# A change to a kernel

A Trainium2 kernel in raw Bass. Each change is traced through the code before it is run; then its result is given, and at the end why.

## The inputs

The reference program's inputs, by name, type and shape:

~~~text
x: float32 [4096, 128]
adj: float32 [4096, 4096]
L0_gnn_kernel: float32 [128, 128]
L0_gnn_bias: float32 [128]
L0_gnn_beta: float32 [4096]
L0_ffn_Wr: float32 [128, 64]
L0_ffn_br: float32 [64]
L0_ffn_W1: float32 [64, 128, 256]
L0_ffn_b1: float32 [64, 256]
L0_ffn_W2: float32 [64, 256, 128]
L0_ffn_b2: float32 [64, 128]
~~~

## The kernel

This version passes the check below. Parts that the changes do not touch are left out, as marked.

~~~python
from contextlib import ExitStack
import numpy as np
import concourse.bass as bass
from concourse import mybir
ALU = mybir.AluOpType
ACT = mybir.ActivationFunctionType
AX_X = mybir.AxisListType.X
F32 = mybir.dt.float32
F32R = mybir.dt.float32r
BF16 = mybir.dt.bfloat16
I32 = mybir.dt.int32
U32 = mybir.dt.uint32
P = 128
N = 4096
D = 128
H = 256
E = 64
K = 2
EPS = 1e-5
HC = H // P
TILES = N // P
GT = 4
NT = 2 * GT
GN = GT * P
GROUPS = N // GN
CJ = 4
CHUNKS = TILES // CJ
ROW = D + 4
ANSWER = D
PAD_DMAS = 8
PAD_RUN = 8
PAD_BLOCKS = P // PAD_RUN // PAD_DMAS
PADS = ((0, 0, 1, 0, 1, 0, 0, 1), (0, 1, 0, 1, 1, 1, 1, 0))
EXPERT_ROWS = N
NO_ANSWER = 1 << 20
SKIP = 1 << 21
B1_COL = H + HC * D
B2_COL = B1_COL + HC
WCOLS = B2_COL + 1
QUAD = 4
SLOTS = 8
SP_SLOTS = 4
BUFS, DEEP = 2, 4
EARLY = 2 * SLOTS
REST_CAP = N * K // P + E
OCTETS = (EARLY + REST_CAP) // SLOTS
SPLIT = 7
FIRST_SPLITS = (5, 6)
PARTS = 3
RING = 5
BATCHES = ((4, 4), (8, 4), (12, 8), (20, 8), (28, 4), (0, 4))
X_BEFORE = (1, 3, 4, 6)
OUT_CH = 4
OUT_STEPS = TILES // OUT_CH
def batch_of(j):
    return next(b for b, (first, count) in enumerate(BATCHES) if first <= j < first + count)
def half_made(b):
    return sum(count // 2 for _, count in BATCHES[:b])
def dve_half(b):
    first, count = BATCHES[b]
    return range(first, first + count // 2)
def act_half(b):
    first, count = BATCHES[b]
    return range(first + count // 2, first + count)
def z_made(j):
    b = batch_of(j)
    if j in dve_half(b):
        return "dve", half_made(b) + j - dve_half(b)[0] + 1
    return "act", half_made(b) + j - act_half(b)[0] + 1
def chunk_order(g):
    return [k for k in range(CHUNKS) if k != g] + [g]
def chunk_no(g, k):
    return g * CHUNKS + k
def is_split(g, k):
    return k < SPLIT if g > 0 else k in FIRST_SPLITS
def split_no(g, k):
    return len(FIRST_SPLITS) + (g - 1) * SPLIT + k if g > 0 else FIRST_SPLITS.index(k)
def chunk_of_split(m):
    if m < len(FIRST_SPLITS):
        return chunk_no(0, FIRST_SPLITS[m])
    m -= len(FIRST_SPLITS)
    return chunk_no(m // SPLIT + 1, m % SPLIT)
def slot_of(g, k):
    return chunk_no(g, k) % RING
def landed(g, k):
    return 16 * (chunk_no(g, k) // RING + 1)
def all_scattered(g):
    return (g // 2 + 1) * GT * K * 16
def lone_wait(eng, semaphore, value, passed):
    eng.wait_ge(semaphore, value)
    eng.sem_inc(passed, 1)
class Steps:
    def __init__(self, eng, sem):
        self.eng, self.sem, self.n = eng, sem, 0
    def after(self, instruction):
        instruction.then_inc(self.sem, 1)
        self.n += 1
        self.eng.wait_ge(self.sem, self.n)
def program(nc, x, adj_t, gnn_w, gnn_b, beta, wr, br, w_pack, out):
    rows = nc.dram_tensor("dispatched_rows", [E * EXPERT_ROWS, ROW], F32).ap()
    y_tok = nc.dram_tensor("expert_answers", [N * K, D], F32).ap()
    with ExitStack() as ctx:
        def sb(name, shape, dt=F32):
            return ctx.enter_context(nc.sbuf_tensor(name, shape, dt))
        def sem(name):
            return ctx.enter_context(nc.semaphore(name))
        def psum(name, cols):
            return ctx.enter_context(nc.psum_tensor(name, [P, cols], F32))
# ... lines 109 to 117 left out
        wrow_ps = spare_bank
        early_ps = spare_bank
        xt_ps = [rank_bank, spare_bank]
        up_ps = agg_ps
# ... lines 122 to 132 left out
        gnn_b_sb = sb("gnn_b_sb", [P, D])
        wr_sb = sb("wr_sb", [P, E])
        br_sb = sb("br_sb", [P, E])
        beta_sb = sb("beta_sb", [P, TILES])
        ident = sb("ident", [P, P])
        last_row = sb("last_row", [P, P])
        before = sb("before", [P, P], BF16)
        ones_b = sb("ones_b", [P, P], BF16)
        ones_f = sb("ones_f", [P, P])
        iota_e = sb("iota_e", [P, E])
        iota_back = sb("iota_back", [P, 1])
        iota_part = sb("iota_part", [P, 1])
        answer_tab = sb("answer_tab", [P, TILES, K])
        eps_sb = sb("eps_sb", [P, 1])
        pad_rows = sb("pad_rows", [P, PAD_RUN * ROW])
        stats = sb("stats", [P, NT, 6])
        mv = sb("mv", [P, NT, 2])
        stats0 = sb("stats0", [P, 2, NT, 6])
        mv0 = sb("mv0", [P, TILES, 2])
# ... lines 152 to 175 left out
        spare = sb("spare", [P, E])
# ... lines 177 to 182 left out
        own_spare = sb("own_spare", [P, E])
        in_use, expert, first, latest, wanted, taken_row, start_row, again = (
            sb(name, [P, 1])[:] for name in ("in_use", "expert", "first", "latest", "wanted", "taken_row", "start_row", "again"))
# ... lines 186 to 192 left out
        handled = sb("handled", [P, E])
        own_handled = sb("own_handled", [P, E])
        held = sb("held", [P, 1])[:]
        base = sb("base", [P, 1])[:]
# ... lines 197 to 199 left out
        def in_ring(cols, pattern, **sizes):
            nonlocal taken
            taken += cols
            assert taken <= RING * CJ * GN
            return ring[:, taken - cols:taken].rearrange(pattern, **sizes)
        w_sb = in_ring(SLOTS * WCOLS, "p (s c) -> p s c", s=SLOTS)
# ... lines 206 to 248 left out
        rank_done = sem("rank_done")
        diff_ready = sem("diff_ready")
        ex_ready = sem("ex_ready")
        slots_ready = sem("slots_ready")
        scattered = [sem(f"scattered{b}") for b in range(2)]
        early_total_done = sem("early_total_done")
        early_list_ready = sem("early_list_ready")
        early_list_turned = sem("early_list_turned")
        early_table_ready = sem("early_table_ready")
        total_done = sem("total_done")
        list_ready = sem("list_ready")
        list_turned = sem("list_turned")
        table_ready = sem("table_ready")
        skip_ready = sem("skip_ready")
        tile_in = [sem(f"tile_in{s}") for s in range(SLOTS)]
        x_turned = sem("x_turned")
        xt_ready = sem("xt_ready")
        up_done = sem("up_done")
        h_ready = sem("h_ready")
# ... lines 268 to 275 left out
        def quads_in_use(eng):
            return eng.value_load(table[1:2, 0:1], min_val=REST_CAP // 2 // QUAD, max_val=(EARLY + REST_CAP) // QUAD)
        def load_starts(engine, starts, first, tiles):
            return nc.values_load_multi_w_load_instructions(
                starts[0:1, bass.ds(first, tiles)], engines=[engine], min_val=0, max_val=E * EXPERT_ROWS - P)[1]
        def wait_scattered_before_last(eng):
            eng.wait_ge(scattered[GROUPS % 2], all_scattered(GROUPS - 2))
            eng.wait_ge(scattered[(GROUPS - 1) % 2], all_scattered(GROUPS - 3))
        def wait_all_scattered(eng):
            eng.wait_ge(scattered[GROUPS % 2], all_scattered(GROUPS - 2))
            eng.wait_ge(scattered[(GROUPS - 1) % 2], all_scattered(GROUPS - 1))
        def load_weights(eng, start, s):
            eng.dma_start(w_sb[:, s], w_pack[bass.ds(start // EXPERT_ROWS, 1)].rearrange("a p c -> (a p) c")).then_inc(tile_in[s], 16)
        def load_rows(eng, start, s):
            eng.dma_start(xin[:, s], rows[bass.ds(start, P), :]).then_inc(tile_in[s], 16)
        def load_tile(eng, start, s):
            load_weights(eng, start, s)
            load_rows(eng, start, s)
        def ahead(eng, turn, half, quads, steps):
            start, end = half * QUAD, half * QUAD + QUAD
            alike = end - max(distance for distance, _ in steps)
            def run(tiles, with_next):
                for s in tiles:
                    for distance, step in steps:
                        n = s + distance
                        if n < end or with_next:
                            if n < SLOTS:
                                step(turn, n)
                            else:
                                step(turn + 1, n - SLOTS)
# ... lines 306 to 313 left out
        SP, ACTIVATION = mybir.EngineType.SP, mybir.EngineType.Activation
        def group(g):
            return slice(g * GT, g * GT + GT)
        block = ctx.enter_context(nc.Block())
        @block.sync
        def _(sp):
            x_tiles = x.rearrange("(p t) f -> p t f", p=P)
            def load_x(b):
                first, count = BATCHES[b]
                sp.dma_start(x_sb[:, first:first + count], x_tiles[:, first:first + count]).then_inc(x_in[b], 16)
            load_x(0)
            def load_chunk(g, k):
                before_n = chunk_no(g, k) - RING
                if before_n >= 0:
                    before_g, before_k = before_n // CHUNKS, before_n % CHUNKS
                    if is_split(before_g, before_k):
                        sp.wait_ge(lo_ready, split_no(before_g, before_k) + 1)
                    else:
                        sp.wait_ge(chunk_used, before_n + 1)
                s = slot_of(g, k)
                sp.dma_start(adj_sb[:, s], adj_t[g, chunk_order(g)[k]]).then_inc(adj_in[s], 16)
            for k in range(CHUNKS):
                load_chunk(0, k)
# ... lines 337 to 339 left out
                if k == 1:
                    sp.wait_ge(bias_zero, 1)
                    sp.dma_start(gnn_w_sb[:], gnn_w).then_inc(params_in, 16)
                    sp.dma_start(beta_sb[:], beta).then_inc(params_in, 16)
                    sp.dma_start(gnn_b_sb[P - 1:P, :], gnn_b.partition_broadcast(1)).then_inc(params_in, 16)
                    sp.dma_start(wr_sb[:], wr).then_inc(params_in, 16)
                    sp.dma_start(br_sb[:], br.partition_broadcast(P)).then_inc(params_in, 16)
            sp.wait_ge(consts, 1)
            blocks = rows.rearrange("(e s r) c -> e s (r c)", e=E, r=PAD_RUN)
            padded = 0
            for g in range(1, GROUPS):
                for k in range(CHUNKS):
                    load_chunk(g, k)
                    for _ in range(PADS[g - 1][k] if g <= len(PADS) else 0):
                        start = padded // PAD_BLOCKS % 2 * E
                        sp.dma_start(blocks[:, padded:padded + PAD_BLOCKS],
                                     pad_rows[start:start + E, None, :].to_broadcast([E, PAD_BLOCKS, PAD_RUN * ROW])).then_inc(prefilled, 16)
                        padded += PAD_BLOCKS
            assert padded == P // PAD_RUN
            def next_tile(start, turn, s):
                sp.wait_ge(down_done, turn * SLOTS + (s + 1 + DEEP))
                load_tile(sp, start, s)
            sp.wait_ge(early_table_ready, 1)
            starts = load_starts(SP, early_table, 0, SP_SLOTS)
            for s in range(SP_SLOTS):
                load_weights(sp, starts[s], s)
            wait_scattered_before_last(sp)
            for s in range(SP_SLOTS):
                load_rows(sp, starts[s], s)
            starts = load_starts(SP, early_table, SLOTS, SP_SLOTS)
            for s in range(SP_SLOTS):
                next_tile(starts[s], 0, s)
            sp.wait_ge(table_ready, 1)
            quads = quads_in_use(sp)
            wait_all_scattered(sp)
            with sp.Fori(1, OCTETS - 1) as turn:
                with sp.If(turn * 2 + 2 < quads):
                    starts = load_starts(SP, table, turn * SLOTS + (SLOTS - EARLY), SP_SLOTS)
                    for s in range(QUAD):
                        next_tile(starts[s], turn, s)
                    with sp.If(turn * 2 + 3 < quads):
                        for s in range(QUAD, SP_SLOTS):
                            next_tile(starts[s], turn, s)
            for s in range(SLOTS):
                sp.wait_ge(y_out[s], ((quads + (1 if s < QUAD else 0)) // 2) * 16)
            answers = y_tok.rearrange("(p t k) f -> p t k f", p=P, k=K)
            for c in range(OUT_STEPS):
                sp.dma_start(y_in[:, c * OUT_CH:(c + 1) * OUT_CH], answers[:, c * OUT_CH:(c + 1) * OUT_CH]).then_inc(y_back[c], 16)
            for c in range(OUT_STEPS):
                sp.wait_ge(o_ready, c + 1)
                sp.dma_start(out.rearrange("(p t) f -> p t f", p=P)[:, c * OUT_CH:(c + 1) * OUT_CH],
                             x_sb[:, c * OUT_CH:(c + 1) * OUT_CH]).then_inc(stored, 16)
            sp.wait_ge(stored, 16 * OUT_STEPS)
        @block.gpsimd
        def _(pool):
# ... lines 395 to 398 left out
            pool.memset(gnn_b_sb[:], 0.0).then_inc(bias_zero, 1)
            pool.memset(ident[:], 0.0)
            pool.memset(last_row[:], 0.0)
            pool.memset(before[:], 0.0)
            pool.memset(ones_f[:], 1.0)
            pool.memset(seen[:], 0.0)
            own.after(pool.memset(payload[:, :, :, :, ANSWER + 1:ROW], 0.0))
            pool.affine_select(out=ident[:], in_=ident[:], compare_op=ALU.not_equal, fill=1.0, base=0,
                               pattern=[[-1, P]], channel_multiplier=1)
            pool.affine_select(out=last_row[:], in_=last_row[:], compare_op=ALU.not_equal, fill=1.0, base=1 - P,
                               pattern=[[0, P]], channel_multiplier=1)
            pool.affine_select(out=before[:], in_=before[:], compare_op=ALU.is_ge, fill=1.0, base=0,
                               pattern=[[-1, P]], channel_multiplier=1)
            pool.iota(iota_e[:], [[1, E]], base=0, channel_multiplier=0, allow_small_or_imprecise_dtypes=True)
            pool.iota(iota_back[:], [[0, 1]], base=-P, channel_multiplier=1, allow_small_or_imprecise_dtypes=True)
            pool.iota(iota_part[:], [[0, 1]], base=0, channel_multiplier=1, allow_small_or_imprecise_dtypes=True)
            pool.iota(answer_tab[:], [[K, TILES], [1, K]], base=0, channel_multiplier=TILES * K,
                      allow_small_or_imprecise_dtypes=True)
            own.after(pool.memset(pad_rows[:], 0.0))
            pool.memset(pad_rows[:].rearrange("p (r c) -> p r c", r=PAD_RUN)[:, :, ANSWER:ANSWER + 1], float(NO_ANSWER))
            own.after(pool.tensor_copy(gnn_wd[:, D:D + 1], last_row[:, 0:1]))
            pool.sem_inc(consts, 1)
            def low_z(b):
                first, count = BATCHES[b]
                pool.wait_ge(z_hi_ready, b + 1)
                for t in range(first, first + count, GT):
                    quad = slice(t, t + GT)
                    pool.tensor_tensor(z_lo[:, quad, :], z_sb[:, quad, :], z_hi[:, quad, :].bitcast(F32),
                                       ALU.subtract).then_inc(z_lo_ready, 1)
            for b in range(len(BATCHES)):
                low_z(b)
            def dispatch(g):
# ... lines 431 to 444 left out
                for t in range(GT):
                    for k in range(K):
                        pool.indirect_dma_start(rows, bass.IndirectOffsetOnAxis(ap=slot[:, b, t, k:k + 1], axis=0),
                                                payload[:, b, t, k, :], None).then_inc(scattered[b], 16)
            for g in range(GROUPS):
                dispatch(g)
            pool.wait_ge(table_ready, 1)
            quads = quads_in_use(pool)
            with pool.Fori(0, OCTETS) as turn:
                for half in range(2):
                    with pool.If(turn * 2 + half < quads):
                        for s in range(half * QUAD, half * QUAD + QUAD):
                            lone_wait(pool, y_ready, turn * SLOTS + (s + 1 + DEEP), passed)
                            pool.indirect_dma_start(y_tok, bass.IndirectOffsetOnAxis(ap=ans[:, s:s + 1], axis=0),
                                                    y_sb[:, s, :], None, bounds_check=N * K - 1,
                                                    oob_is_err=False).then_inc(y_out[s], 16)
        @block.scalar
        def _(act):
# ... lines 463 to 465 left out
            def root_z(b):
                first, count = BATCHES[b]
                act.wait_ge(var0, b + 1)
                nc.scalar.activation(root0[:, first:first + count], mv0[:, first:first + count, 1], ACT.Sqrt,
                                     bias=eps_sb[:]).then_inc(std0, 1)
            def make_z(b):
                act.wait_ge(shift0, b + 1)
                for t in act_half(b):
                    nc.scalar.activation(z_sb[:, t, 0:D - 1], x_sb[:, t, 0:D - 1], ACT.Identity,
                                         bias=shift0_sb[:, t:t + 1], scale=rstd0[:, t:t + 1]).then_inc(z_by_act, 1)
            def high_z(b):
                first, count = BATCHES[b]
                act.wait_ge(z_by_act, half_made(b + 1))
                act.wait_ge(z_by_dve, half_made(b + 1))
                nc.scalar.copy(z_hi[:, first:first + count, :], z_sb[:, first:first + count, :]).then_inc(z_hi_ready, 1)
            root_z(0)
            for b in range(len(BATCHES)):
# ... lines 483 to 486 left out
            def round_chunk(g, k):
                if g == GROUPS:
                    return
                act.wait_ge(adj_in[slot_of(g, k)], landed(g, k))
                m = split_no(g, k)
                if m >= PARTS:
                    act.wait_ge(chunk_used, chunk_of_split(m - PARTS) + 1)
                nc.scalar.copy(high[:, m % PARTS], adj_sb[:, slot_of(g, k)]).then_inc(hi_ready, 1)
            def copy_agg(g):
                act.wait_ge(chunk_used, (g + 1) * CHUNKS)
                nc.scalar.copy(agg_sb[:], agg_ps[g % 2][:]).then_inc(agg_copied, 1)
            def root(g):
                act.wait_ge(var1, g + 1)
                nc.scalar.activation(std[:, 0:GT], mv[:, 0:GT, 1], ACT.Sqrt, bias=eps_sb[:]).then_inc(std1, 1)
            def normalise(g):
                act.wait_ge(shift_ready, g + 1)
                if g >= 2:
                    act.wait_ge(scattered[g % 2], all_scattered(g - 2))
                for t in range(GT):
                    last = nc.scalar.activation(payload[:, g % 2, t, :, 0:D],
                                                x_sb[:, g * GT + t:g * GT + t + 1, :].to_broadcast([P, K, D]), ACT.Identity,
                                                bias=shift[:, t:t + 1], scale=rstd[:, t:t + 1])
                last.then_inc(z1_ready, 1)
            def copy_z1t(g):
                act.wait_ge(z1_turned, g + 1)
                nc.scalar.copy(z1t[:], turn_ps[:]).then_inc(z1t_ready, 1)
            for k in FIRST_SPLITS:
                round_chunk(0, k)
            for k in range(PARTS):
                round_chunk(1, k)
            for g in range(1, GROUPS):
                copy_agg(g - 1)
                round_chunk(g, 3)
                root(g - 1)
                round_chunk(g, 4)
                normalise(g - 1)
                round_chunk(g, 5)
                copy_z1t(g - 1)
                round_chunk(g, 6)
                for k in range(PARTS):
                    round_chunk(g + 1, k)
            copy_agg(GROUPS - 1)
            root(GROUPS - 1)
            normalise(GROUPS - 1)
            copy_z1t(GROUPS - 1)
            act.wait_ge(early_list_turned, 1)
            nc.scalar.copy(early_table[:], early_ps[0:1, E:E + EARLY]).then_inc(early_table_ready, 1)
            act.wait_ge(early_table_ready, 1)
            starts = load_starts(ACTIVATION, early_table, SP_SLOTS, SLOTS - SP_SLOTS)
            for s in range(SP_SLOTS, SLOTS):
                load_weights(act, starts[s - SP_SLOTS], s)
            wait_scattered_before_last(act)
            for s in range(SP_SLOTS, SLOTS):
                load_rows(act, starts[s - SP_SLOTS], s)
            act.wait_ge(diff_ready, 1)
            nc.scalar.activation(ex[:], diff[:], ACT.Exp).then_inc(ex_ready, 1)
            act.sem_inc(y_ready, DEEP)
            def copy_y(turn, s):
                act.wait_ge(down_done, turn * SLOTS + (s + 1 + DEEP))
                nc.scalar.copy(y_sb[:, s, :], down_ps[s % DEEP][:, 0:D]).then_inc(y_ready, 1)
            starts = load_starts(ACTIVATION, early_table, SLOTS + SP_SLOTS, SLOTS - SP_SLOTS)
            for s in range(SLOTS):
                copy_y(0, s)
                if s >= SP_SLOTS:
                    load_tile(act, starts[s - SP_SLOTS], s)
            act.wait_ge(table_ready, 1)
            quads = quads_in_use(act)
            wait_all_scattered(act)
            def copy_octet(turn):
                for half in range(2):
                    with act.If(turn * 2 + half < quads):
                        for s in range(half * QUAD, half * QUAD + QUAD):
                            copy_y(turn, s)
            with act.Fori(1, OCTETS - 1) as turn:
                with act.If(turn * 2 + 3 < quads):
                    starts = load_starts(ACTIVATION, table, turn * SLOTS + (SLOTS + SP_SLOTS - EARLY), SLOTS - SP_SLOTS)
                    for s in range(SLOTS):
                        copy_y(turn, s)
# ... lines 565 to 576 left out
        def _(dve):
            own = Steps(dve, dve_own)
            v = nc.vector
            def spread_x(b):
                first, count = BATCHES[b]
                dve.wait_ge(x_in[b], 16)
                for t in range(count):
                    last = v.bn_stats(stats0[:, b % 2, t, :], x_sb[:, first + t, :])
                own.after(last)
                for t in range(count):
                    last = v.bn_aggr(mv0[:, first + t, :], stats0[:, b % 2, t, :])
                last.then_inc(var0, 1)
            def make_z(b):
                first, count = BATCHES[b]
                tiles = slice(first, first + count)
                dve.wait_ge(std0, b + 1)
                own.after(v.reciprocal(rstd0[:, tiles], root0[:, tiles]))
                v.scalar_tensor_tensor(out=shift0_sb[:, tiles], in0=mv0[:, tiles, 0], scalar=-1.0, in1=rstd0[:, tiles],
                                       op0=ALU.mult, op1=ALU.mult).then_inc(shift0, 1)
                for t in dve_half(b):
                    v.tensor_scalar(z_sb[:, t, 0:D - 1], x_sb[:, t, 0:D - 1], mv0[:, t, 0:1], rstd0[:, t:t + 1],
                                    ALU.subtract, ALU.mult).then_inc(z_by_dve, 1)
            spread_x(0)
            for b in range(len(BATCHES)):
# ... lines 601 to 603 left out
            def low_part(g, k):
                if g == GROUPS:
                    return
                m = split_no(g, k)
                dve.wait_ge(hi_ready, m + 1)
                v.tensor_tensor(low[:, m % PARTS], adj_sb[:, slot_of(g, k)], high[:, m % PARTS].bitcast(F32),
                                ALU.subtract).then_inc(lo_ready, 1)
            def residual(g):
                dve.wait_ge(gnn_done, g + 1)
# ... lines 613 to 624 left out
            def shifts(g):
                dve.wait_ge(std1, g + 1)
                own.after(v.reciprocal(rstd[:, 0:GT], std[:, 0:GT]))
                v.scalar_tensor_tensor(out=shift[:], in0=mv[:, 0:GT, 0], scalar=-1.0, in1=rstd[:, 0:GT],
                                       op0=ALU.mult, op1=ALU.mult).then_inc(shift_ready, 1)
            def add_diag(g):
                k = CHUNKS - 1
                dve.wait_ge(adj_in[slot_of(g, k)], landed(g, k))
                for t in range(GT):
                    own_rows = adj_sb[:, slot_of(g, k), t, t * P:(t + 1) * P]
                    v.scalar_tensor_tensor(out=own_rows, in0=ident[:], scalar=beta_sb[:, g * GT + t:g * GT + t + 1], in1=own_rows,
                                           op0=ALU.mult, op1=ALU.add).then_inc(diag_added, 1)
            def choose(g):
                dve.wait_ge(logits_done, g + 1)
                own.after(v.tensor_tensor(logits[:], logit_ps, br_sb[:, None, :].to_broadcast([P, GT, E]), ALU.add))
                for t in range(GT):
                    last = v.max(top[:, g * GT + t, :], logits[:, t, :])
                own.after(last)
                for t in range(GT):
                    last = v.max_index(top_i[:, t, :], top[:, g * GT + t, :], logits[:, t, :])
                own.after(last)
                own.after(v.tensor_tensor(hot[:], iota_e[:, None, None, :].to_broadcast([P, GT, K, E]),
                                          top_i[:, :, 0:K].to_broadcast([P, GT, K, E]), ALU.is_equal))
                if g > 1:
                    dve.wait_ge(seen_ready, g - 1)
                v.tensor_tensor(mask[:, g % 2], hot[:, :, 0, :], hot[:, :, 1, :], ALU.add).then_inc(mask_ready, 1)
            def place(g):
                dve.wait_ge(rank_done, g + 1)
                for k in range(K):
                    last = v.tensor_tensor(work[:, :, k, :], hot[:, :, k, :], rank_ps, ALU.mult)
                own.after(last)
                own.after(v.tensor_reduce(rank[:], work[:], AX_X, ALU.add))
                v.scalar_tensor_tensor(out=slot[:, g % 2], in0=top_i[:, :, 0:K], scalar=float(EXPERT_ROWS),
                                       in1=rank[:], op0=ALU.mult, op1=ALU.add).then_inc(slots_ready, 1)
            dve.wait_ge(consts, 1)
            dve.wait_ge(wrow_done, 1)
            own.after(v.tensor_tensor(gnn_wd[:, 0:D], gnn_w_sb[:], wrow_ps[:, 0:D], ALU.subtract))
            v.tensor_tensor(gnn_wd[:, 0:D], gnn_wd[:, 0:D], gnn_b_sb[:], ALU.add).then_inc(wd_ready, 1)
            for k in FIRST_SPLITS:
# ... lines 664 to 667 left out
            for g in range(1, GROUPS):
                residual(g - 1)
                low_part(g, 3)
                shifts(g - 1)
                low_part(g, 4)
                low_part(g, 5)
                low_part(g, 6)
                add_diag(g)
                choose(g - 1)
                low_part(g + 1, 0)
                place(g - 1)
                low_part(g + 1, 1)
                low_part(g + 1, 2)
            residual(GROUPS - 1)
            shifts(GROUPS - 1)
            dve.wait_ge(early_total_done, 1)
            own.after(v.tensor_copy(cnt_i[:], early_ps[:, 0:E]))
            own.after(v.tensor_scalar(tiles_i[:], cnt_i[:], 7, None, ALU.logical_shift_right))
            own.after(v.tensor_copy(tiles_f[:], tiles_i[:]))
            own.after(v.tensor_tensor_scan(upto[:], tiles_f[:], ones_f[:, 0:E], 0.0, ALU.add, ALU.mult))
            own.after(v.tensor_scalar(capped[:], upto[:], float(EARLY), None, ALU.min))
            early_total = capped[:, E - 1:E]
            v.tensor_copy(handled[:, 0:1], capped[:, 0:1])
            v.tensor_tensor(handled[:, 1:E], capped[:, 1:E], capped[:, 0:E - 1], ALU.subtract)
            v.tensor_scalar(skip_tab[:, 0:EARLY], iota_e[:, 0:EARLY], early_total, float(SKIP), ALU.is_ge, ALU.mult)
            v.tensor_scalar(past[:], capped[:], iota_part[:], None, ALU.is_le)
            v.tensor_tensor(in_use, iota_part[:], early_total, ALU.is_lt)
            own.after(v.scalar_tensor_tensor(out=lw[:], in0=capped[:], scalar=iota_part[:], in1=capped[:], op0=ALU.is_le, op1=ALU.mult))
            v.tensor_reduce(expert, past[:], AX_X, ALU.add)
            own.after(v.tensor_reduce(first, lw[:], AX_X, ALU.max))
            own.after(v.tensor_scalar(wanted, iota_part[:], first, float(P), ALU.subtract, ALU.mult))
            own.after(v.scalar_tensor_tensor(out=start_row, in0=expert, scalar=float(EXPERT_ROWS), in1=wanted,
                                             op0=ALU.mult, op1=ALU.add))
            v.tensor_copy(early_lst[:, 1:2], in_use)
            v.tensor_tensor(early_lst[:, 0:1], start_row, in_use, ALU.mult).then_inc(early_list_ready, 1)
            choose(GROUPS - 1)
            place(GROUPS - 1)
            v.tensor_tensor(diff[:], top[:, :, 1], top[:, :, 0], ALU.subtract).then_inc(diff_ready, 1)
            dve.wait_ge(total_done, 1)
            v.tensor_scalar(spare[:], last_ps[:, 0:E], float(-P), 0.0, ALU.add, ALU.max)
            own.after(v.tensor_scalar(cnt_i[:], last_ps[:, 0:E], float(P - 1), None, ALU.add))
            own.after(v.tensor_scalar(tiles_i[:], cnt_i[:], 7, None, ALU.logical_shift_right))
            own.after(v.tensor_copy(tiles_f[:], tiles_i[:]))
            own.after(v.tensor_tensor(tiles_f[:], tiles_f[:], handled[:], ALU.subtract))
            own.after(v.tensor_tensor_scan(upto[:], tiles_f[:], ones_f[:, 0:E], 0.0, ALU.add, ALU.mult))
            total = upto[:, E - 1:E]
            v.tensor_scalar(past[:], upto[:], iota_part[:], None, ALU.is_le)
            v.scalar_tensor_tensor(out=lw[:], in0=upto[:], scalar=iota_part[:], in1=upto[:], op0=ALU.is_le, op1=ALU.mult)
            v.tensor_tensor(in_use, iota_part[:], total, ALU.is_lt)
            own.after(v.tensor_scalar(q_i[:, 0:1], total, float(EARLY + QUAD - 1), None, ALU.add))
            v.tensor_scalar(q_i[:, 1:2], q_i[:, 0:1], 2, None, ALU.logical_shift_right)
            own.after(v.tensor_reduce(expert, past[:], AX_X, ALU.add))
            v.tensor_reduce(first, lw[:], AX_X, ALU.max)
            v.scalar_tensor_tensor(out=own_handled[:], in0=iota_e[:], scalar=expert, in1=handled[:], op0=ALU.is_equal, op1=ALU.mult)
            own.after(v.scalar_tensor_tensor(out=own_spare[:], in0=iota_e[:], scalar=expert, in1=spare[:], op0=ALU.is_equal, op1=ALU.mult))
            v.tensor_reduce(latest, own_spare[:], AX_X, ALU.add)
            own.after(v.tensor_reduce(held, own_handled[:], AX_X, ALU.add))
            own.after(v.tensor_tensor(base, first, held, ALU.subtract))
            own.after(v.tensor_scalar(wanted, iota_part[:], base, float(P), ALU.subtract, ALU.mult))
            own.after(v.tensor_tensor(taken_row, wanted, latest, ALU.min))
            own.after(v.scalar_tensor_tensor(out=start_row, in0=expert, scalar=float(EXPERT_ROWS), in1=taken_row,
                                             op0=ALU.mult, op1=ALU.add))
            v.tensor_tensor(lst[:, 0:1], start_row, in_use, ALU.mult)
            v.tensor_copy(lst[:, 1:2], q_i[:, 1:2])
            own.after(v.tensor_tensor(again, wanted, taken_row, ALU.subtract))
            own.after(v.tensor_scalar(again, again, float(-P), in_use, ALU.add, ALU.mult))
            own.after(v.tensor_scalar(again_diag[:], ident[:], again, None, ALU.mult))
            dve.sem_inc(list_ready, 1)
            dve.wait_ge(list_turned, 1)
            v.tensor_copy(table[:], last_ps[0:2, 0:P]).then_inc(table_ready, 1)
            v.tensor_scalar(skip_tab[:, EARLY:EARLY + P], last_ps[:, P:2 * P], iota_back[:], float(SKIP), ALU.is_gt, ALU.mult).then_inc(skip_ready, 1)
            dve.wait_ge(ex_ready, 1)
            own.after(v.tensor_scalar(den[:], ex[:], 1.0, None, ALU.add))
            own.after(v.reciprocal(den[:], den[:]))
            v.tensor_copy(gates[:, :, 0], den[:])
            own.after(v.tensor_tensor(gates[:, :, 1], ex[:], den[:], ALU.mult))
            dve.sem_inc(gates_done, 1)
            dve.wait_ge(skip_ready, 1)
            dve.sem_inc(xt_ready, BUFS)
            dve.sem_inc(h_ready, BUFS)
            quads = quads_in_use(dve)
            def copy_xt(turn, s):
                dve.wait_ge(x_turned, turn * SLOTS + (s + 1 + BUFS))
                dve.wait_ge(up_done, turn * SLOTS + (s + 1))
                v.tensor_copy(xt_sb[:, s % 2, :], xt_ps[s % 2][:, 0:P]).then_inc(xt_ready, 1)
            def relu(turn, s):
                if not isinstance(turn, int) or turn > 0:
                    dve.wait_ge(y_out[s], turn * 16)
                v.tensor_tensor(ans[:, s:s + 1], xin[:, s, ANSWER:ANSWER + 1],
                                skip_tab[:, bass.ds(turn * SLOTS + s, 1)], ALU.add)
                dve.wait_ge(up_done, turn * SLOTS + (s + 1 + BUFS))
                dve.wait_ge(down_done, turn * SLOTS + (s + 1))
                for c in range(HC):
                    last = v.tensor_scalar(h_sb[:, s % DEEP, c, :], up_ps[s % 2][:, c * P:(c + 1) * P],
                                           w_sb[:, s, B1_COL + c:B1_COL + c + 1], 0.0, ALU.add, ALU.max)
                last.then_inc(h_ready, 1)
            steps = [(1, relu), (3, copy_xt)]
# ... lines 765 to 767 left out
            copy_xt(0, 2)
            for half in range(2):
                ahead(dve, 0, half, None, steps)
            with dve.Fori(1, OCTETS) as turn:
                for half in range(2):
                    with dve.If(turn * 2 + half < quads):
                        ahead(dve, turn, half, quads, steps)
            for c in range(OUT_STEPS):
                tiles = range(c * OUT_CH, (c + 1) * OUT_CH)
# ... lines 777 to 785 left out
        def _(pe):
            mm = nc.tensor.matmul
            def warm(products, where):
                for _ in range(products):
                    mm(where[:, 0:512], ones_b[:], ones_b[:, None, :].to_broadcast([P, GT, P]), start=True, stop=True)
# ... lines 791 to 793 left out
            def gnn(g):
                if g > 0:
                    pe.wait_ge(var1, g)
                pe.wait_ge(wd_ready, 1)
                pe.wait_ge(agg_copied, g + 1)
                for t in range(GT):
                    last = mm(gnn_ps[:, t // 2, t % 2, :], agg_sb[:, t * P:(t + 1) * P], gnn_wd[:], start=True, stop=True)
                last.then_inc(gnn_done, 1)
            def turn_z1(g):
                pe.wait_ge(z1_ready, g + 1)
                for t in range(GT):
                    last = nc.tensor.transpose(turn_ps[:, t * P:(t + 1) * P], payload[:, g % 2, t, 0, 0:D], ident[:])
                last.then_inc(z1_turned, 1)
            def router(g):
                pe.wait_ge(z1t_ready, g + 1)
                for t in range(GT):
                    last = mm(logit_ps[:, t, :], z1t[:, t * P:(t + 1) * P], wr_sb[:], start=True, stop=True)
                last.then_inc(logits_done, 1)
            def ranks(g):
                pe.wait_ge(mask_ready, g + 1)
                if g > 0:
                    pe.wait_ge(seen_ready, g)
                mm(rank_ps, before[:], mask[:, g % 2], start=True, stop=False)
                mm(rank_ps, ones_b[:], seen[:, None, :].to_broadcast([P, GT, E]), start=False, stop=False)
                for t in range(1, GT):
                    last = mm(rank_ps[:, t:GT, :], ones_b[:], mask[:, g % 2, t - 1:t, :].to_broadcast([P, GT - t, E]),
                              start=False, stop=(t == GT - 1))
                last.then_inc(rank_done, 1)
            def whole_chunk(g, k, step):
                pe.wait_ge(adj_in[slot_of(g, k)], landed(g, k))
                if k == CHUNKS - 1:
                    pe.wait_ge(diag_added, (g + 1) * GT)
                for u in range(CJ):
                    j = chunk_order(g)[k] * CJ + u
                    step(k * CJ + u, j)
                    last = mm(agg_ps[g % 2][:], z_sb[:, j, :], adj_sb[:, slot_of(g, k), u, :],
                              start=(k + u == 0), stop=(k + 1 == CHUNKS and u + 1 == CJ))
                last.then_inc(chunk_used, 1)
            def split_chunk(g, k, step):
                m = split_no(g, k)
                pe.wait_ge(hi_ready, m + 1)
                first = chunk_order(g)[k] * CJ
                for u in range(CJ):
                    step(k * CJ + u, first + u)
                    mm(agg_ps[g % 2][:], z_hi[:, first + u, :], high[:, m % PARTS, u, :], start=(k + u == 0), stop=False)
                    mm(agg_ps[g % 2][:], z_lo[:, first + u, :], high[:, m % PARTS, u, :], start=False, stop=False)
                pe.wait_ge(lo_ready, m + 1)
                for u in range(CJ):
                    last = mm(agg_ps[g % 2][:], z_hi[:, first + u, :], low[:, m % PARTS, u, :], start=False, stop=False)
                last.then_inc(chunk_used, 1)
            def no_step(_, j):
                pass
            def z_here(_, j):
                maker, made = z_made(j)
                pe.wait_ge(z_by_dve if maker == "dve" else z_by_act, made)
            for k in range(CHUNKS):
# ... lines 850 to 854 left out
                if k == CHUNKS // 2:
                    pe.wait_ge(consts, 1)
                    pe.wait_ge(params_in, 16 * 5)
                    mm(wrow_ps[:, 0:D], last_row[:], gnn_w_sb[:], start=True, stop=True).then_inc(wrow_done, 1)
            pe.wait_ge(z_lo_ready, TILES // GT)
            for g in range(1, GROUPS):
                def step(j, _):
                    if j == 2:
                        gnn(g - 1)
                    if j == 16:
                        turn_z1(g - 1)
                    if j == 20:
                        router(g - 1)
                    if j == 28:
                        ranks(g - 1)
                for k in range(CHUNKS):
                    (split_chunk if is_split(g, k) else whole_chunk)(g, k, step)
            pe.wait_ge(seen_ready, GROUPS - 1)
            mm(early_ps[:, 0:E], ones_b[:], seen[:], start=True, stop=True).then_inc(early_total_done, 1)
            gnn(GROUPS - 1)
            turn_z1(GROUPS - 1)
            router(GROUPS - 1)
            pe.wait_ge(early_list_ready, 1)
            nc.tensor.transpose(early_ps[0:2, E:E + P], early_lst[:], ident[:]).then_inc(early_list_turned, 1)
            ranks(GROUPS - 1)
            pe.wait_ge(seen_ready, GROUPS)
            mm(last_ps[:, 0:E], ones_b[:], seen[:], start=True, stop=True).then_inc(total_done, 1)
            warm(13, turn_ps)
            pe.wait_ge(list_ready, 1)
            nc.tensor.transpose(last_ps[0:2, 0:P], lst[:], ident[:])
            mm(last_ps[:, P:2 * P], ones_f[:], again_diag[:], start=True, stop=True).then_inc(list_turned, 1)
            warm(12, turn_ps)
            pe.wait_ge(table_ready, 1)
            pe.wait_ge(skip_ready, 1)
            pe.sem_inc(x_turned, BUFS)
            pe.sem_inc(up_done, BUFS)
            pe.sem_inc(down_done, DEEP)
            quads = quads_in_use(pe)
            def turn_x(turn, s):
                pe.wait_ge(tile_in[s], turn * 32 + 32)
                pe.wait_ge(xt_ready, turn * SLOTS + (s + 1))
                nc.tensor.transpose(xt_ps[s % 2][:, 0:P], xin[:, s, 0:D], ident[:]).then_inc(x_turned, 1)
            def up(turn, s):
                pe.wait_ge(xt_ready, turn * SLOTS + (s + 1 + BUFS))
                pe.wait_ge(h_ready, turn * SLOTS + (s + 1))
                for c in range(HC):
                    last = mm(up_ps[s % 2][:, c * P:(c + 1) * P], w_sb[:, s, c * P:(c + 1) * P], xt_sb[:, s % 2, :],
                              start=True, stop=True)
                last.then_inc(up_done, 1)
            def down(turn, s):
                pe.wait_ge(y_ready, turn * SLOTS + (s + 1))
                y = down_ps[s % DEEP][:, 0:D]
                mm(y, w_sb[:, s, B2_COL:B2_COL + 1].to_broadcast([P, P]), ident[:], start=True, stop=False)
                pe.wait_ge(h_ready, turn * SLOTS + (s + 1 + BUFS))
                for c in range(HC):
                    last = mm(y, h_sb[:, s % DEEP, c, :], w_sb[:, s, H + c * D:H + (c + 1) * D],
                              start=False, stop=(c == HC - 1))
                last.then_inc(down_done, 1)
            turn_x(0, 0)
            turn_x(0, 1)
            up(0, 0)
            turn_x(0, 2)
            up(0, 1)
            with pe.Fori(0, OCTETS) as turn:
                for half in range(2):
                    with pe.If(turn * 2 + half < quads):
                        ahead(pe, turn, half, quads, [(3, turn_x), (0, down), (2, up)])
def kernel(x, adj, L0_gnn_kernel, L0_gnn_bias, L0_gnn_beta, L0_ffn_Wr, L0_ffn_br, L0_ffn_W1, L0_ffn_b1, L0_ffn_W2, L0_ffn_b2):
    import concourse.bacc as bacc
    from concourse.bass_utils import run_bass_kernel_spmd
    a = np.asarray
    adj_t = a(adj).reshape(P, GROUPS, GT, P, CHUNKS, CJ).transpose(1, 4, 3, 5, 2, 0).reshape(GROUPS, CHUNKS, P, CJ, GN)
    w1 = a(L0_ffn_W1)
    w2 = a(L0_ffn_W2).reshape(E, HC, P, D).transpose(0, 2, 1, 3).reshape(E, P, HC * D)
    b1 = a(L0_ffn_b1).reshape(E, HC, P).transpose(0, 2, 1)
    b2 = a(L0_ffn_b2).reshape(E, P, 1)
    arrays = {
        "x": a(x), "adj_t": adj_t, "gnn_w": a(L0_gnn_kernel), "gnn_b": a(L0_gnn_bias),
        "beta": a(L0_gnn_beta).reshape(P, TILES), "wr": a(L0_ffn_Wr), "br": a(L0_ffn_br),
        "w_pack": np.concatenate([w1, w2, b1, b2], axis=2),
    }
    arrays = {name: np.ascontiguousarray(v) for name, v in arrays.items()}
    nc = bacc.Bacc("TRN2", target_bir_lowering=False, num_devices=1)
    args = [nc.dram_tensor(name, v.shape, mybir.dt.from_np(v.dtype), kind="ExternalInput").ap() for name, v in arrays.items()]
    out = nc.dram_tensor("out", [N, D], F32, kind="ExternalOutput").ap()
    program(nc, *args, out)
    result = run_bass_kernel_spmd(nc, [arrays], core_ids=[0])
    return result.results[0]["out"]
~~~

## The check

Each version is built for the chip and then run in the instruction-level simulator with its race detector on. The run must end, and the outputs must be finite and agree with the reference within bounds. A version can fail by a data race, a semaphore race, a deadlock, NaN or inf, wrong values, a read of memory that it has not written, or a refusal by the build. The simulator fills memory that was never written with NaN and refuses most reads of bytes that still belong to an earlier tile.

## Change 1, to the kernel above

~~~diff
--- before.py
+++ after.py
@@ -35,8 +35,8 @@
 NO_ANSWER = 1 << 20
 SKIP = 1 << 21
 B1_COL = H + HC * D
-B2_COL = B1_COL + HC
-WCOLS = B2_COL + 1
+WCOLS = B1_COL + HC
+AHEAD = 2
 QUAD = 4
 SLOTS = 8
 SP_SLOTS = 4
@@ -96,7 +96,7 @@
         instruction.then_inc(self.sem, 1)
         self.n += 1
         self.eng.wait_ge(self.sem, self.n)
-def program(nc, x, adj_t, gnn_w, gnn_b, beta, wr, br, w_pack, out):
+def program(nc, x, adj_t, gnn_w, gnn_b, beta, wr, br, w_pack, b2, out):
     rows = nc.dram_tensor("dispatched_rows", [E * EXPERT_ROWS, ROW], F32).ap()
     y_tok = nc.dram_tensor("expert_answers", [N * K, D], F32).ap()
     with ExitStack() as ctx:
@@ -139,7 +139,13 @@
         before = sb("before", [P, P], BF16)
         ones_b = sb("ones_b", [P, P], BF16)
         ones_f = sb("ones_f", [P, P])
-        iota_e = sb("iota_e", [P, E])
+        iota_twice = sb("iota_twice", [P, 2, E])
+        iota_e = iota_twice[:, 0, :]
+        b2_in = sb("b2_in", [P, D])
+        b2_parts = sb("b2_parts", [P, D], F32R)
+        own_expert = sb("own_expert", [P, 2, E])
+        chosen = sb("chosen", [P, EARLY + P + AHEAD])
+        of_tile = sb("of_tile", [P, SLOTS], F32R)
         iota_back = sb("iota_back", [P, 1])
         iota_part = sb("iota_part", [P, 1])
         answer_tab = sb("answer_tab", [P, TILES, K])
@@ -255,6 +261,15 @@
         early_list_ready = sem("early_list_ready")
         early_list_turned = sem("early_list_turned")
         early_table_ready = sem("early_table_ready")
+        b2_landed = sem("b2_landed")
+        b2_high_ready = sem("b2_high_ready")
+        b2_ready = sem("b2_ready")
+        early_chosen_turned = sem("early_chosen_turned")
+        chosen_turned = sem("chosen_turned")
+        chosen_ready = sem("chosen_ready")
+        chosen_copied = sem("chosen_copied")
+        own_expert_ready = sem("own_expert_ready")
+        rest_chosen_ready = sem("rest_chosen_ready")
         total_done = sem("total_done")
         list_ready = sem("list_ready")
         list_turned = sem("list_turned")
@@ -355,6 +370,9 @@
                         sp.dma_start(blocks[:, padded:padded + PAD_BLOCKS],
                                      pad_rows[start:start + E, None, :].to_broadcast([E, PAD_BLOCKS, PAD_RUN * ROW])).then_inc(prefilled, 16)
                         padded += PAD_BLOCKS
+                if g == 2:
+                    for half in range(2):
+                        sp.dma_start(b2_in[half * E:(half + 1) * E, :], b2).then_inc(b2_landed, 16)
             assert padded == P // PAD_RUN
             def next_tile(start, turn, s):
                 sp.wait_ge(down_done, turn * SLOTS + (s + 1 + DEEP))
@@ -409,8 +427,9 @@
                                pattern=[[0, P]], channel_multiplier=1)
             pool.affine_select(out=before[:], in_=before[:], compare_op=ALU.is_ge, fill=1.0, base=0,
                                pattern=[[-1, P]], channel_multiplier=1)
-            pool.iota(iota_e[:], [[1, E]], base=0, channel_multiplier=0, allow_small_or_imprecise_dtypes=True)
+            pool.iota(iota_twice[:], [[0, 2], [1, E]], base=0, channel_multiplier=0, allow_small_or_imprecise_dtypes=True)
             pool.iota(iota_back[:], [[0, 1]], base=-P, channel_multiplier=1, allow_small_or_imprecise_dtypes=True)
+            pool.memset(chosen[:, EARLY + P:], 0.0)
             pool.iota(iota_part[:], [[0, 1]], base=0, channel_multiplier=1, allow_small_or_imprecise_dtypes=True)
             pool.iota(answer_tab[:], [[K, TILES], [1, K]], base=0, channel_multiplier=TILES * K,
                       allow_small_or_imprecise_dtypes=True)
@@ -523,6 +542,9 @@
                 round_chunk(g, 5)
                 copy_z1t(g - 1)
                 round_chunk(g, 6)
+                if g == 3:
+                    act.wait_ge(b2_landed, 2 * 16)
+                    nc.scalar.copy(b2_parts[:], b2_in[:]).then_inc(b2_high_ready, 1)
                 for k in range(PARTS):
                     round_chunk(g + 1, k)
             copy_agg(GROUPS - 1)
@@ -538,10 +560,18 @@
             wait_scattered_before_last(act)
             for s in range(SP_SLOTS, SLOTS):
                 load_rows(act, starts[s - SP_SLOTS], s)
+            act.wait_ge(early_chosen_turned, 1)
+            nc.scalar.copy(chosen[:, 0:EARLY], early_ps[:, E + P:E + P + EARLY]).then_inc(chosen_ready, 1)
             act.wait_ge(diff_ready, 1)
             nc.scalar.activation(ex[:], diff[:], ACT.Exp).then_inc(ex_ready, 1)
             act.sem_inc(y_ready, DEEP)
+            act.wait_ge(chosen_ready, 1)
+            for s in range(AHEAD):
+                nc.scalar.copy(of_tile[:, s:s + 1], chosen[:, s:s + 1]).then_inc(chosen_copied, 1)
+            def copy_chosen(tile, s):
+                nc.scalar.copy(of_tile[:, s:s + 1], chosen[:, bass.ds(tile, 1)]).then_inc(chosen_copied, 1)
             def copy_y(turn, s):
+                copy_chosen(turn * SLOTS + (s + AHEAD), (s + AHEAD) % SLOTS)
                 act.wait_ge(down_done, turn * SLOTS + (s + 1 + DEEP))
                 nc.scalar.copy(y_sb[:, s, :], down_ps[s % DEEP][:, 0:D]).then_inc(y_ready, 1)
             starts = load_starts(ACTIVATION, early_table, SLOTS + SP_SLOTS, SLOTS - SP_SLOTS)
@@ -550,6 +580,7 @@
                 if s >= SP_SLOTS:
                     load_tile(act, starts[s - SP_SLOTS], s)
             act.wait_ge(table_ready, 1)
+            act.wait_ge(rest_chosen_ready, 1)
             quads = quads_in_use(act)
             wait_all_scattered(act)
             def copy_octet(turn):
@@ -674,6 +705,9 @@
                 low_part(g, 6)
                 add_diag(g)
                 choose(g - 1)
+                if g == 4:
+                    dve.wait_ge(b2_high_ready, 1)
+                    v.tensor_tensor(b2_parts[E:P, :], b2_in[E:P, :], b2_parts[E:P, :].bitcast(F32), ALU.subtract).then_inc(b2_ready, 1)
                 low_part(g + 1, 0)
                 place(g - 1)
                 low_part(g + 1, 1)
@@ -695,6 +729,7 @@
             own.after(v.scalar_tensor_tensor(out=lw[:], in0=capped[:], scalar=iota_part[:], in1=capped[:], op0=ALU.is_le, op1=ALU.mult))
             v.tensor_reduce(expert, past[:], AX_X, ALU.add)
             own.after(v.tensor_reduce(first, lw[:], AX_X, ALU.max))
+            v.tensor_scalar(own_expert[:], iota_twice[:], expert, None, ALU.is_equal)
             own.after(v.tensor_scalar(wanted, iota_part[:], first, float(P), ALU.subtract, ALU.mult))
             own.after(v.scalar_tensor_tensor(out=start_row, in0=expert, scalar=float(EXPERT_ROWS), in1=wanted,
                                              op0=ALU.mult, op1=ALU.add))
@@ -718,8 +753,8 @@
             v.tensor_scalar(q_i[:, 1:2], q_i[:, 0:1], 2, None, ALU.logical_shift_right)
             own.after(v.tensor_reduce(expert, past[:], AX_X, ALU.add))
             v.tensor_reduce(first, lw[:], AX_X, ALU.max)
-            v.scalar_tensor_tensor(out=own_handled[:], in0=iota_e[:], scalar=expert, in1=handled[:], op0=ALU.is_equal, op1=ALU.mult)
-            own.after(v.scalar_tensor_tensor(out=own_spare[:], in0=iota_e[:], scalar=expert, in1=spare[:], op0=ALU.is_equal, op1=ALU.mult))
+            v.scalar_tensor_tensor(out=own_handled[:], in0=iota_e, scalar=expert, in1=handled[:], op0=ALU.is_equal, op1=ALU.mult)
+            own.after(v.scalar_tensor_tensor(out=own_spare[:], in0=iota_e, scalar=expert, in1=spare[:], op0=ALU.is_equal, op1=ALU.mult))
             v.tensor_reduce(latest, own_spare[:], AX_X, ALU.add)
             own.after(v.tensor_reduce(held, own_handled[:], AX_X, ALU.add))
             own.after(v.tensor_tensor(base, first, held, ALU.subtract))
@@ -733,6 +768,8 @@
             own.after(v.tensor_scalar(again, again, float(-P), in_use, ALU.add, ALU.mult))
             own.after(v.tensor_scalar(again_diag[:], ident[:], again, None, ALU.mult))
             dve.sem_inc(list_ready, 1)
+            dve.wait_ge(early_chosen_turned, 1)
+            v.tensor_scalar(own_expert[:], iota_twice[:], expert, None, ALU.is_equal).then_inc(own_expert_ready, 1)
             dve.wait_ge(list_turned, 1)
             v.tensor_copy(table[:], last_ps[0:2, 0:P]).then_inc(table_ready, 1)
             v.tensor_scalar(skip_tab[:, EARLY:EARLY + P], last_ps[:, P:2 * P], iota_back[:], float(SKIP), ALU.is_gt, ALU.mult).then_inc(skip_ready, 1)
@@ -742,6 +779,8 @@
             v.tensor_copy(gates[:, :, 0], den[:])
             own.after(v.tensor_tensor(gates[:, :, 1], ex[:], den[:], ALU.mult))
             dve.sem_inc(gates_done, 1)
+            dve.wait_ge(chosen_turned, 1)
+            v.tensor_copy(chosen[:, EARLY:EARLY + P], early_ps[:, 2 * P:3 * P]).then_inc(rest_chosen_ready, 1)
             dve.wait_ge(skip_ready, 1)
             dve.sem_inc(xt_ready, BUFS)
             dve.sem_inc(h_ready, BUFS)
@@ -876,6 +915,8 @@
             router(GROUPS - 1)
             pe.wait_ge(early_list_ready, 1)
             nc.tensor.transpose(early_ps[0:2, E:E + P], early_lst[:], ident[:]).then_inc(early_list_turned, 1)
+            pe.wait_ge(early_table_ready, 1)
+            nc.tensor.transpose(early_ps[:, E + P:E + 2 * P], own_expert[:], ident[:]).then_inc(early_chosen_turned, 1)
             ranks(GROUPS - 1)
             pe.wait_ge(seen_ready, GROUPS)
             mm(last_ps[:, 0:E], ones_b[:], seen[:], start=True, stop=True).then_inc(total_done, 1)
@@ -883,7 +924,11 @@
             pe.wait_ge(list_ready, 1)
             nc.tensor.transpose(last_ps[0:2, 0:P], lst[:], ident[:])
             mm(last_ps[:, P:2 * P], ones_f[:], again_diag[:], start=True, stop=True).then_inc(list_turned, 1)
+            pe.wait_ge(chosen_ready, 1)
+            pe.wait_ge(own_expert_ready, 1)
+            nc.tensor.transpose(early_ps[:, 2 * P:3 * P], own_expert[:], ident[:]).then_inc(chosen_turned, 1)
             warm(12, turn_ps)
+            pe.wait_ge(b2_ready, 1)
             pe.wait_ge(table_ready, 1)
             pe.wait_ge(skip_ready, 1)
             pe.sem_inc(x_turned, BUFS)
@@ -904,7 +949,8 @@
             def down(turn, s):
                 pe.wait_ge(y_ready, turn * SLOTS + (s + 1))
                 y = down_ps[s % DEEP][:, 0:D]
-                mm(y, w_sb[:, s, B2_COL:B2_COL + 1].to_broadcast([P, P]), ident[:], start=True, stop=False)
+                pe.wait_ge(chosen_copied, turn * SLOTS + (s + 1))
+                mm(y, of_tile[:, s:s + 1].to_broadcast([P, P]), b2_parts[:], start=True, stop=False)
                 pe.wait_ge(h_ready, turn * SLOTS + (s + 1 + BUFS))
                 for c in range(HC):
                     last = mm(y, h_sb[:, s % DEEP, c, :], w_sb[:, s, H + c * D:H + (c + 1) * D],
@@ -927,11 +973,10 @@
     w1 = a(L0_ffn_W1)
     w2 = a(L0_ffn_W2).reshape(E, HC, P, D).transpose(0, 2, 1, 3).reshape(E, P, HC * D)
     b1 = a(L0_ffn_b1).reshape(E, HC, P).transpose(0, 2, 1)
-    b2 = a(L0_ffn_b2).reshape(E, P, 1)
     arrays = {
         "x": a(x), "adj_t": adj_t, "gnn_w": a(L0_gnn_kernel), "gnn_b": a(L0_gnn_bias),
         "beta": a(L0_gnn_beta).reshape(P, TILES), "wr": a(L0_ffn_Wr), "br": a(L0_ffn_br),
-        "w_pack": np.concatenate([w1, w2, b1, b2], axis=2),
+        "w_pack": np.concatenate([w1, w2, b1], axis=2), "b2": a(L0_ffn_b2),
     }
     arrays = {name: np.ascontiguousarray(v) for name, v in arrays.items()}
     nc = bacc.Bacc("TRN2", target_bir_lowering=False, num_devices=1)
~~~

### Trace

1. Hunks in order.
- Constants: `B2_COL` goes, `WCOLS` shrinks by one column, `AHEAD = 2`.
- `program` takes `b2` [64,128]; the host drops it from `w_pack`.
- New SBUF: `iota_twice` [P,2,E] with `iota_e` as a view of it, `b2_in`, `b2_parts` (F32R), `own_expert` [P,2,E], `chosen` [P,146], `of_tile` [P,8] (F32R).
- Nine new semaphores.
- SP: two DMAs into the halves of `b2_in` at g == 2.
- Pool: iota into `iota_twice`; memset of `chosen[:, 144:146]`.
- ACT: copy `b2_in` to `b2_parts` at g == 3; copy `early_ps[:, 192:208]` to `chosen[:, 0:16]`; `copy_chosen` inside `copy_y`; wait on `rest_chosen_ready`.
- DVE: low part of b2 at g == 4; two writes of `own_expert`; copy `early_ps[:, 256:384]` to `chosen[:, 16:144]`.
- PE: two transposes of `own_expert` into `early_ps`; wait on `b2_ready`; `down` seeds with `of_tile` against `b2_parts`.

2. The b2 chain. Both DMAs add 16 to `b2_landed` and ACT waits for 32, the full count of both. DVE waits `b2_high_ready` 1, reads `b2_parts[64:128]` and rewrites it in place; both inputs start at partition 64, the same quadrant. PE waits `b2_ready` before the loop. Rows 0-63 hold the rounded part and rows 64-127 the remainder. A column of `of_tile` is 1 at partitions e and 64+e, so the matmul sums both parts. Both operands are F32R and each was written with an F32R output.

3. Does `iota_e` still work in `choose` and `skip_tab`? It is now an access pattern of shape [P,64]. `iota_e[:, None, None, :]` and `iota_e[:, 0:EARLY]` index it along the same dims. Pool writes it before `own.after(pool.memset(pad_rows...))` and `consts`, and DVE waits `consts` before `choose`.

4. First `own_expert` write. `expert` comes from a `tensor_reduce` with no increment, followed by `own.after(v.tensor_reduce(first, ...))`; that wait on the later instruction of the same queue covers it. The write is followed by `own.after(... wanted ...)` and then by `early_list_ready`, which PE waits on before its transpose. The transpose input is a 3-D pattern [128,2,64], contiguous, 128 elements per partition, into [128,128]. The Trainium skill does not say whether a transpose takes such a shape, so a refusal stays possible but unshown.

5. Second `own_expert` write. `dve.wait_ge(early_chosen_turned, 1)` puts it after PE's first read, and `own_expert_ready` puts PE's second read after it. No cycle forms: `early_chosen_turned` needs `early_table_ready`, which needs `early_list_turned` and ACT's `copy_z1t(7)`, all of which precede.

6. The spare bank (`early_ps`, `wrow_ps`, `xt_ps[1]`). The Trainium skill, "PSUM — Partial Sum Buffer", states that two engines on one bank and quadrant collide even at different columns and even read against read. The accesses from the write that raises `early_total_done` on, in order:
- PE writes [0:64], then `early_total_done`; DVE reads it before `early_list_ready`.
- PE transposes into [64:192], then `early_list_turned`; ACT reads it and raises `early_table_ready`.
- PE waits `early_table_ready` and writes [192:320], then `early_chosen_turned`.
- ACT reads [192:208] and raises `chosen_ready`.
- PE waits `chosen_ready` and writes [256:384], then `chosen_turned`.
- DVE waits `chosen_turned`, reads [256:384] and raises `rest_chosen_ready`.
Each link so far has its wait, and column 384 lies inside the 512 of the bank.

7. The next user of that bank is `turn_x(0, 1)`, which writes `xt_ps[1][:, 0:128]` in `spare_bank`. Is it ordered after DVE's new read? It waits `tile_in[1]` 32 and `xt_ready >= 2`. That value is first met by `dve.sem_inc(xt_ready, BUFS)`. On DVE the order is: the copy out of `early_ps` with `then_inc(rest_chosen_ready)`, then `dve.wait_ge(skip_ready, 1)`, then the `sem_inc`. `skip_ready` was raised by an earlier instruction and is already 1, since three `own.after` waits lie between. Nothing on DVE waits for the copy itself. The same PSUM page states that a sequencer-only increment fires once earlier instructions are dispatched, not completed, so `xt_ready` can reach 2 while the copy still reads the bank.

8. Do PE's other waits close this? Before `turn_x(0, 1)` PE waits `b2_ready`, `table_ready` and `skip_ready`, all raised by DVE instructions earlier than the copy. PE never waits `rest_chosen_ready`; only ACT does, after its first octet. `tile_in[1]` comes from SP loads that follow `early_table_ready` and the scatter waits, with no tie to the copy. `turn_x(0, 0)` waits `tile_in[0]` 32 and `xt_ready >= 1`, the second met by the same `sem_inc`, and `up(0, 0)`, which would wait for `xt_ready >= 3`, comes after `turn_x(0, 1)`. In the passing code the last PSUM read by DVE was covered by the wait on `skip_ready`; the new read sits after that instruction. So a PE write to columns 0:128 and a DVE read of columns 256:384 of one bank, all quadrants, are unordered. The bytes are disjoint, so the finding rests on the bank rule. Lines 765 to 767 are left out, but they follow the `sem_inc` and cannot order it.

9. `chosen` reads on ACT. The prologue waits `chosen_ready` and copies columns 0 and 1. Turn 0 copies tiles 2..9, all below 16. Turn 1 copies tiles 10..17, after `act.wait_ge(rest_chosen_ready, 1)`. `REST_CAP` = 128 and `OCTETS` = 18, so the last turn is 17 and s = 7 reads tile 136+9 = 145, inside 146 columns. Columns 144 and 145 come from Pool's memset, which reaches ACT through `consts`, PE and `early_list_turned`.

10. `chosen_copied` counts. The prologue gives 2; `copy_y` for tile n raises it to n+3. `down` for tile n needs n+1, supplied by `copy_y(n-2)`, whose `copy_chosen` stands before its own `down_done` wait. It follows `copy_y(n-3)`, which needs `down(n-3)`, already issued by PE. For n = 0, 1 the prologue suffices; for n = 2 the start of `copy_y(0,0)` does. No deadlock appears. Lines 565 to 576 and part of `ahead` are left out.

11. Reuse of `of_tile`. `copy_y(n)` writes the slot last read by `down(n-6)`. ACT has passed the wait for `down(n-1)` in `copy_y(n-1)`, and `down_done` rises in matmul order, which the Trainium skill, "TensorE: Matmul & The Clock Gate", gives as program order for start and end. The earlier read is therefore complete.

12. Values for unused tiles: `expert` reaches 64, the one-hot column is all zero, the bias is 0, and `skip_tab` pushes those answers out of bounds. SBUF growth is about 2.6 KiB per partition; the total cannot be formed from the printed lines.

13. Weighing. The b2 chain, the counts and the `of_tile` ring close. A build refusal of the 3-D transpose input or of the F32R operands is possible but not shown. The one printed gap is the spare bank: DVE's copy from `early_ps[:, 2*P:3*P]` has no order against `turn_x(0, 1)`, because `xt_ready` is raised by a sequencer increment with no wait on that copy. It passes only if the detector judges PSUM by bytes or treats the `sem_inc` as following the copy. The forecast is a data race of the PSUM bank kind.

Verdict before the run: it fails with a data race (chance of passing: 35 in 100).

### Result

The version failed with a data race.

~~~text
PsumBankConflict: PSUM bank conflict (core 0): PE WRITE(bank7) and the earlier DVE READ(bank7) both use PSUM bank 7, partitions 0-31, and nothing orders them: the earlier instruction is DVE instruction #471 and engine PE is only synchronized with DVE instructions through #470.
Prior Instruction I-2584 : DVE TensorCopy wait:S[chosen_turned]>=1 out=[dt.float32@chosen_set+16:[[146, 128], [1, 128]]] in=[dt.float32@bank7_set+256:[[512, 128], [1, 128]]]  update:S[rest_chosen_ready]++1
Current Instruction I-4069 :  PE Matmult wait:S[xt_ready]>=2 out=[dt.float32@bank7_set:[[512, 128], [1, 128]]] in=[dt.float32@ident_set:[[128, 128], [1, 128]], dt.float32@adj_ring_set+4244:[[10240, 128], [1, 128]]] start_tensor_calc=True stop_tensor_calc=True is_transpose=True tile_size=(128, 128) tile_position=(0, 0)  update:S[x_turned]++1
~~~

## Trying a fix

Steps 7 and 8 found this fault: DVE #471 is the copy out of `early_ps[:, 2 * P:3 * P]`, PE's I-4069 is `turn_x(0, 1)` into bank 7. `S[xt_ready]>=2` is met by a `sem_inc` covering DVE only through #470, without `rest_chosen_ready`.

~~~diff
--- before.py
+++ after.py
@@ -783,4 +783,5 @@
             v.tensor_copy(chosen[:, EARLY:EARLY + P], early_ps[:, 2 * P:3 * P]).then_inc(rest_chosen_ready, 1)
             dve.wait_ge(skip_ready, 1)
+            dve.wait_ge(rest_chosen_ready, 1)
             dve.sem_inc(xt_ready, BUFS)
             dve.sem_inc(h_ready, BUFS)
~~~

DVE raises `xt_ready` only after its copy has completed, so `turn_x(0, 1)` follows the read of bank 7. The copy needs `chosen_turned`, which PE raises before waiting for anything released here, so no cycle forms. No count or space changes, and ACT's wait on `rest_chosen_ready` still holds. A second fault in the loop's `of_tile` copies or in the values may have been hidden, but the counts close. Chance of passing: 86 in 100.

The patched version passed the check.

The pass confirms that the wait on `rest_chosen_ready` closes the one conflict reported, and it ends the forecast's doubt about hidden faults only for this check's input; the patched version was not run on a chip. It cures the fault and keeps the whole change. It gives up an overlap: `turn_x(0, 0)`, which writes `rank_bank`, also waits for the copy. A PE wait just before `turn_x(0, 1)` would spare that.

## Why change 1 failed

The PSUM page that step 6 names decides the case: two engines on one bank and quadrant collide even at disjoint columns, and a sequencer-only increment follows dispatch, not completion. Before the change the bank's last read ahead of `turn_x(0, 1)` was ACT's copy into `early_table`, and `turn_x(0, 1)` waited on `tile_in[1]`, whose SP loads follow `early_table_ready`. On a chip an overlap would raise a collision error and mostly give wrong read data, here the one-hot columns that select the b2 row.

The trace in hindsight. Steps 7 and 8 decided it. Step 12 is false in "about 2.6 KiB": growth per partition is 256 + 512 + 512 + 512 + 584 + 32 = 2408 bytes, about 2.4 KiB; the narrower `w_sb` lies inside the existing ring and frees nothing. The result settles step 13's doubt, since the detector judges by bank and does not order the copy before the `sem_inc`. The patched version keeps the 3-D transpose input and the F32R operands, so the build accepts them. Step 10's finding of no deadlock rested partly on left-out lines; the patched version's run ends.

To carry over. When a change adds an engine's access to a PSUM bank, find the next access by another engine to the same bank and quadrants, under any name, and check that a chain of waits, direct or through other engines, puts it after the completion of the added one, even if the columns are disjoint. A priming `sem_inc` placed after the read does not show that the read has completed, unless the engine waits for that completion before it.
